# A change to a kernel

A Trainium2 kernel in raw Bass. Each change is traced through the code before it is run; then its result is given, and at the end why.

## The inputs

From the reference program:

~~~python
kernel_name = 'mk_adj_resnorm_d1_adj_r2_1de125'
_drawn_inputs = setup_inputs
def setup_inputs(seed: int=0):
    np.random.seed(seed)
    _w = jnp.asarray
    def _rec_inputs():
        import jax
        import jax.numpy as jnp
        _gk = jax.random.key(seed)
        x = -0.0005207 + 1.001 * jax.random.normal(jax.random.fold_in(_gk, 1), (2048, 256), jnp.float32)
        _a = jax.random.bernoulli(jax.random.fold_in(_gk, 2), 0.0078125, (2048, 2048))
        adj = _a.astype(jnp.int32)
        return (x, adj)
    x, adj = _rec_inputs()
    def _L0_gnn_setup():
        import jax, jax.numpy as jnp
        import numpy as np
        N = 2048
        STATE_DIM = 256
        OUTPUT_DIM = 256
        N_STEPS = 5
        W_STD = 0.02
        def _lin_params(key, out_dim, in_dim):
            W = jax.random.normal(key, (out_dim, in_dim), dtype=jnp.float32) * W_STD
            b = jnp.zeros((out_dim,), dtype=jnp.float32)
            return (W, b)
        key = jax.random.key(seed)
        ks = jax.random.split(key, 10)
        prop_state = jax.random.normal(ks[0], (N, STATE_DIM), dtype=jnp.float32)
        A = jax.random.randint(ks[1], (N, N), 0, 2, dtype=jnp.int64)
        in_W, in_b = _lin_params(ks[2], STATE_DIM, STATE_DIM)
        out_W, out_b = _lin_params(ks[3], STATE_DIM, STATE_DIM)
        r_W, r_b = _lin_params(ks[4], STATE_DIM, 3 * STATE_DIM)
        z_W, z_b = _lin_params(ks[5], STATE_DIM, 3 * STATE_DIM)
        h_W, h_b = _lin_params(ks[6], STATE_DIM, 3 * STATE_DIM)
        o1_W, o1_b = _lin_params(ks[7], STATE_DIM, STATE_DIM)
        o2_W, o2_b = _lin_params(ks[8], OUTPUT_DIM, STATE_DIM)
        return {'prop_state': prop_state, 'A': A, 'in_W': in_W, 'in_b': in_b, 'out_W': out_W, 'out_b': out_b, 'r_W': r_W, 'r_b': r_b, 'z_W': z_W, 'z_b': z_b, 'h_W': h_W, 'h_b': h_b, 'o1_W': o1_W, 'o1_b': o1_b, 'o2_W': o2_W, 'o2_b': o2_b}
    _L0_gnn_all = _L0_gnn_setup()
    _L0_gnn_in = {k: v for k, v in _L0_gnn_all.items() if k in ('in_W', 'in_b', 'out_W', 'out_b', 'r_W', 'r_b', 'z_W', 'z_b', 'h_W', 'h_b', 'o1_W', 'o1_b', 'o2_W', 'o2_b')}
    del _L0_gnn_all
    return {'x': x, 'adj': adj, 'L0_gnn_in_W': _L0_gnn_in['in_W'], 'L0_gnn_in_b': _L0_gnn_in['in_b'], 'L0_gnn_out_W': _L0_gnn_in['out_W'], 'L0_gnn_out_b': _L0_gnn_in['out_b'], 'L0_gnn_r_W': _L0_gnn_in['r_W'], 'L0_gnn_r_b': _L0_gnn_in['r_b'], 'L0_gnn_z_W': _L0_gnn_in['z_W'], 'L0_gnn_z_b': _L0_gnn_in['z_b'], 'L0_gnn_h_W': _L0_gnn_in['h_W'], 'L0_gnn_h_b': _L0_gnn_in['h_b'], 'L0_gnn_o1_W': _L0_gnn_in['o1_W'], 'L0_gnn_o1_b': _L0_gnn_in['o1_b'], 'L0_gnn_o2_W': _L0_gnn_in['o2_W'], 'L0_gnn_o2_b': _L0_gnn_in['o2_b']}
def setup_inputs(seed=0):
    import zlib
    import numpy as np
    out = dict(_drawn_inputs(seed))
    spreads = {'L0_gnn_in_b': (0.0, 0.1),
     'L0_gnn_out_b': (0.0, 0.1),
     'L0_gnn_r_b': (0.0, 0.8),
     'L0_gnn_z_b': (0.0, 0.8),
     'L0_gnn_h_b': (0.0, 0.797),
     'L0_gnn_o1_b': (0.0, 0.1),
     'L0_gnn_o2_b': (0.0, 0.1)}
    factors = {'L0_gnn_r_W': 8.0}
    for name, (base, spread) in spreads.items():
        noise = np.random.default_rng([zlib.crc32(name.encode()), seed]).standard_normal(out[name].shape)
        drawn = base * np.exp(spread * noise) if base else spread * noise
        out[name] = jnp.asarray(drawn.astype(out[name].dtype))
    for name, factor in factors.items():
        out[name] = (out[name] * factor).astype(out[name].dtype)
    return out
~~~

## The kernel

This version passes the check below. Parts that the changes do not touch are left out, as marked.

~~~python
import concourse.bass as bass
from concourse import mybir
from contextlib import ExitStack
F32 = mybir.dt.float32
F16 = mybir.dt.float16
F8 = mybir.dt.float8e4
I32 = mybir.dt.int32
U32 = mybir.dt.uint32
ACT = mybir.ActivationFunctionType
ALU = mybir.AluOpType
AX = mybir.AxisListType.X
RMAX = bass.bass_isa.ReduceOp.max
RADD = bass.bass_isa.ReduceOp.add
P = 128
N = 2048
D = 256
STEPS = 5
FT = D // P
JT = N // P
CW = 512
CH = N // CW
JC = CW // P
KT = 3 * FT
GD = 3 * D
GT = GD // P
STG = 3
JQ = JT - 2
PAIRS = JT // 2
LAST = STEPS - 1
# ... lines 30 to 35 left out
PASSES = ((0, 0), (0, 1), (1, 0))
X11, X12, X22, XS1, XS2, XS3, XS4 = range(7)
M11, M21, M22, MT1, MT2, MT3, MT4 = range(7)
NX = 7
Y11, Y21, Y22, YT1, YT2, YT3, YT4 = range(7)
# ... lines 41 to 46 stand in the diff
GATE_JOBS = len(TJOBS) - RING_A
def gnn_program(nc, x, x_t, adj, adj_t, io_w, gate_w, o_w, bias, o2_b, out):
    ctx = ExitStack()
    with ctx:
        def sb(name, shape, dt):
            return ctx.enter_context(nc.sbuf_tensor(name, shape, dt))
        def sem(name):
            return ctx.enter_context(nc.semaphore(name))
# ... lines 55 to 57 left out
        half = JT * N // 4
        areg = sb("areg", [P, 2 * half], F32)
        a8 = areg[:, 0:half].bitcast(F8).rearrange("p (j n) -> p j n", j=JT)
        at8 = areg[:, half:].bitcast(F8).rearrange("p (j n) -> p j n", j=JT)
# ... lines 62 to 66 left out
        tg_words = PAIRS * NX * CW // 4
# ... lines 68 to 83 left out
        sop_words = sb("sop_words", [P, NX * CW], F32)
        sop = sop_words[:, :].bitcast(F16).rearrange("p (o s n) -> p o s n", o=NX, s=2)
        split = sop_words[:, 0:4 * CW].bitcast(F16).rearrange("p (c s f n) -> p c s f n", c=2, s=2, f=FT)
        wss = sb("wss", [P, 4, 2, GD // 2], F16)
        w16 = sb("w16", [P, KT, 2, GD], F16)
        o16 = sb("o16", [P, FT, 2, 2 * D], F16)
        pq_words = sb("pq_words", [P, CH * 2 * FT * CW], F32)
        pq = pq_words[:, :].bitcast(F16).rearrange("p (c q s n) -> p c q s n", c=CH, q=2 * FT, s=2)
        slot_words = 2 * FT * CW
        gw = pq_words[:, 0:KT * GD].rearrange("p (k m) -> p k m", k=KT)
        fold = pq_words[:, KT * GD:KT * GD + 2 * FT * GD].rearrange("p (k m) -> p k m", k=2 * FT)
        hid = pq_words[:, 0:FT * CW].rearrange("p (k n) -> p k n", k=FT)
        hid16 = pq_words[:, FT * CW:slot_words].bitcast(F16).rearrange("p (k s n) -> p k s n", k=FT, s=2)
# ... lines 97 to 102 stand in the diff
            .rearrange("p (d i s m) -> p d i s m", d=2, i=4, s=2)
        degd = [w.bitcast(F16).rearrange("p (d n) -> p d n", d=2)
                for w in (pq_words[:, ws_at + 4 * GD:ws_at + 4 * GD + CW], areg[:, tg_words:tg_words + CW])]
        deg_words = sb("deg_words", [P, 2 * N // 2], F32)
        deg = deg_words[:, :].bitcast(F16).rearrange("p (d n) -> p d n", d=2)
# ... lines 108 to 111 left out
        xsum_a = diag_words[:, :]
        tmp = sb("tmp", [P, STG * N], F32)
        stage = tmp[:, :].bitcast(I32).rearrange("p (s n) -> p s n", s=STG)
        r_buf = tmp[:, 0:2 * CW].rearrange("p (f n) -> p f n", f=FT)
        z_buf = tmp[:, 2 * CW:4 * CW].rearrange("p (f n) -> p f n", f=FT)
# ... lines 117 to 123 stand in the diff
        turn_slots = [w.bitcast(F16) for w in (pq_words[:, 0:NX * 2 * P], tmp[:, 8 * CW:8 * CW + NX * 2 * P])]
        diag = [w.bitcast(F16).rearrange("p (j m) -> p j m", j=JT) for w in (diag_words[:, :], tmp[:, 6 * CW:8 * CW])]
        ident = sb("ident", [P, P], F16)
        ones = sb("ones", [P, P], F16)
        bias_sb = sb("bias_sb", [P, 12], F32)
        degc = sb("degc", [P, 2, JT], F32)
        vdeg = sb("vdeg", [P, 2, GT], F32)
# ... lines 131 to 137 left out
        PX, SIG, PW, OMG, OMGP, UG, UO1, UO2, OM1, OM2, T0, T1, SIGX = [scal[:, i:i + 1] for i in range(13)]
        bank = [ctx.enter_context(nc.psum_tensor(f"bank{i}", [P, CW], F32)) for i in range(8)]
        bank_a, bank_b, bank_c, bank_e, bank_f = bank[0], bank[1], bank[2], bank[3], bank[7]
        gate_bank = bank[4:7]
        pair_banks = ((bank[4], bank[5], bank[6], bank_b), (bank_c, bank_a, bank_e, bank_f),
# ... lines 143 to 169 left out
        s_yh, s_yl = sem("s_yh"), sem("s_yl")
        s_wsum, s_wfull, s_wsh, s_wsl, s_gdeg = [sem(n) for n in ("s_wsum", "s_wfull", "s_wsh", "s_wsl", "s_gdeg")]
        s_gp1, s_gp6, s_gp5, s_gp7 = [sem(f"s_gprod{i}") for i in (1, 6, 5, 7)]
        s_gs1, s_gu, s_g12, s_gv, s_g22 = [sem(n) for n in ("s_gs1", "s_gu", "s_g12", "s_gv", "s_g22")]
        s_g21 = sem("s_g21")
# ... lines 175 to 181 stand in the diff
        s_sfull, s_ssum, s_ssh, s_ssl = [sem(n) for n in ("s_sfull", "s_ssum", "s_ssh", "s_ssl")]
        s_turn = [[sem(f"s_turn{f}{b}") for b in range(2)] for f in range(2)]
        s_xs, s_xc, s_xh, s_xl = sem("s_xs"), sem("s_xc"), sem("s_xh"), sem("s_xl")
        s_o1, s_hid, s_hh, s_hl = sem("s_o1"), sem("s_hid"), sem("s_hh"), sem("s_hl")
        s_o2, s_y, s_ln, s_norm = sem("s_o2"), sem("s_y"), sem("s_ln"), sem("s_norm")
# ... lines 187 to 191 left out
        def cols(c):
            return slice(c * CW, (c + 1) * CW)
        def feat(f):
            return slice(f * P, (f + 1) * P)
# ... lines 196 to 199 left out
        def y_order(t, g):
            if g == 0:
                return "y11", "y22", "t1", "t3", "t2", "y21", "t4"
            return ("y22", "t3", "y11", "t1", "t2", "y21", "t4") if paired(t, g) else ("y22", "y12", "y11", "y21")
        def y_before(t, g):
            return sum(len(y_order(i // 4 + 1, i % 4)) for i in range(4 * (t - 1) + g))
        def y_done(t, g, name):
            return y_before(t, g) + y_order(t, g).index(name) + 1
# ... lines 208 to 211 left out
        def y_sum_at(g, name):
            return {"t1": sum_b if g == 0 else sum_v, "t2": sum_a if g == 0 else sum_b,
                    "t3": sum_v if g == 0 else sum_a, "t4": sum_1, "y22": sum_1, "y12": sum_v, "y21": sum_u}[name]
        def pair_unit(t, p, gate):
            return 3 * (2 * (t - 1) + p) + gate
        def pair_at(t, p):
# ... lines 218 to 223 stand in the diff
                return FT * n + f + 1
            return FT * (n - c % 2) + PAIR_ORDER[2].index(PAIR_TILES.index((f, c % 2))) + 1
        def pair_term(p, gate, i, d):
            return ((deg[:, d, cols(2 * p)], vdeg[:, d, FT * gate:FT * gate + 1]),
                    (degd[p][:, d, :], vdif[:, d, 0, gate:gate + 1]),
# ... lines 229 to 277 left out
        block = ctx.enter_context(nc.Block())
        @block.sync
        def _(sp):
# ... lines 281 to 291 left out
            def load_rows(k):
                src = adj if k < JT else adj_t
# ... lines 294 to 332 left out
            def turn_rows(t):
                for n, f in turn_parts(t):
# ... lines 335 to 343 left out
                    src = turn_slots[turn_slot(n)][:, bs.start * P:bs.stop * P]
# ... lines 345 to 363 left out
            def load_rest(c):
                if c >= 2:
                    sp.wait_ge(s_out[c % 2], 32)
                sp.dma_start(y[:, c % 2, :, :], x_v[:, c * JC:(c + 1) * JC, :]).then_inc(s_xr[c % 2], 16)
            for t in range(1, STEPS):
# ... lines 369 to 377 stand in the diff
                    turn_rows(t)
            store_rows(sp, 0)
            load_rest(2)
            store_rows(sp, 1)
            load_rest(3)
# ... lines 383 to 386 left out
        @block.gpsimd
        def _(pool):
# ... lines 389 to 416 left out
            for c in range(CH):
                pool.wait_ge(s_xr[c % 2], 16 * (c // 2 + 1))
                for j in range(JC):
                    last = nc.gpsimd.tensor_tensor(y[:, c % 2, j, :], y[:, c % 2, j, :], b2_all, ALU.add)
                last.then_inc(s_xb, 1)
        @block.scalar
        def _(act):
            def fold_out(d):
                act.wait_ge(s_fold, d + 1)
                for k in range(FT):
                    nc.scalar.copy(fold[:, FT * d + k, 0:CW], bank[FT * d + k][:, :])
                    last = nc.scalar.copy(fold[:, FT * d + k, CW:GD], bank[4 + d][:, k * D:(k + 1) * D])
                last.then_inc(s_fev, 1)
# ... lines 430 to 461 left out
            def state_hi(t, p):
                act.wait_ge(s_new, FT * (CH * (t - 1) + 2 * p + 2))
                act.wait_ge(s_gate, GT * pair_at(t, p))
# ... lines 465 to 467 left out
                act.wait_ge(s_ts, 4 * pair_index(t, p) + 4)
                nc.scalar.activation(sop[:, YT1:, 0, :], state_sums_at, ACT.Identity, scale=SIGX).then_inc(s_soph, 1)
# ... lines 470 to 472 left out
            def rows_hi(n, f):
# ... lines 474 to 477 left out
                if f == 0:
# ... lines 479 to 484 left out
                    nc.scalar.activation(turn[:, 0:4 * P], new[:, 0, :], ACT.Identity, scale=SIGX).then_inc(s_xh, 1)
# ... lines 486 to 493 left out
            def gate_act(n, gi):
                dst = (r_buf, z_buf, h_buf)[gi // FT]
                act.wait_ge(s_gate, GT * n + gi + 1)
                if gi < 2 * FT:
                    need(act, s_new, FT * n if n > CH and n % CH == 2 else FT * n + gi % FT - 1)
                nc.scalar.activation(dst[:, gi % FT, :], gate_bank[gi % 3][:, :],
                                     ACT.Tanh if gi >= 2 * FT else ACT.Sigmoid,
                                     bias=bias_sb[:, 4 + gi:5 + gi], scale=UG).then_inc(s_act, 1)
            def reset_hi(n, f):
                act.wait_ge(s_rs, FT * n + f + 1)
                nc.scalar.activation(rs16[:, 0, f, :], r_buf[:, f, :], ACT.Identity, scale=SIGX).then_inc(s_rsh, 1)
            def seed(n, c, gi):
# ... lines 506 to 510 left out
                nc.scalar.activation(gate_bank[gi % 3][:, :], deg[:, 0, cols(c)], ACT.Identity,
                                     scale=vdeg[:, 0, gi:gi + 1]).then_inc(s_c0, 1)
# ... lines 513 to 545 left out
            def head_act(c):
                for m in range(FT):
                    act.wait_ge(s_o1, FT * c + m + 1)
                    nc.scalar.activation(hid[:, m, :], hidden_bank(c, m)[:, :], ACT.Tanh,
                                         bias=bias_sb[:, 10 + m:11 + m], scale=UO1).then_inc(s_hid, 1)
            def copy_p1(t, g):
                act.wait_ge(s_p1, 4 * (t - 1) + g + 1)
                need(act, s_yl, y_before(t, g))
                if g == 2:
                    act.wait_ge(s_new, FT * pair_at(t, 0) + 1)
                if g == 0 and t > 1:
                    act.wait_ge(s_new, FT * pair_at(t - 1, 1) + 1)
                nc.scalar.copy(sum_1, bank_a[:, :]).then_inc(s_sum1, 1)
            def y_hi(t, g, name):
# ... lines 560 to 576 left out
                src = bank_a[:, :] if name == "y11" else y_sum_at(g, name)
# ... lines 578 to 580 left out
                act.wait_ge(s_gate, GT * (CH * t + (0 if g < 2 else 2)))
                if paired(t, g) and g % 2 and name == y_order(t, g)[0]:
                    act.wait_ge(s_sopl, 2 * pair_index(t, g // 2) + 2)
                nc.scalar.activation(y_dst(t, g, name)[:, 0, :], src, ACT.Copy, scale=PSC).then_inc(s_yh, 1)
# ... lines 585 to 610 left out
            def pair_seed(t, p, gate, s):
                n = pair_at(t, p)
                if gate == 0:
                    act.wait_ge(s_act, GT * n)
# ... lines 615 to 620 left out
                else:
                    act.wait_ge(s_rs, FT * n + PAIR_ORDER[0].index(s) + 1)
                row, scale = pair_term(p, gate, s, 0)
                nc.scalar.activation(pair_banks[gate][s][:, :], row, ACT.Identity, scale=scale).then_inc(s_c0, 1)
            def pair_copy(t, p, gate):
                unit = pair_unit(t, p, gate)
                act.wait_ge(s_gp1, unit + 1)
                if gate == 0:
                    act.wait_ge(s_yl, y_done(t, 2 * p + 1, "t3"))
                need(act, s_g22, unit)
                nc.scalar.copy(sum_a, pair_banks[gate][0][:, :]).then_inc(s_gs1, 1)
            def pair_base_21(t, p, gate):
                act.wait_ge(s_gv, pair_unit(t, p, gate) + 1)
                nc.scalar.copy(pair_banks[gate][3][:, :], sum_a).then_inc(s_g21, 1)
            def pair_act(t, p, gate, i):
                n, s = pair_at(t, p), PAIR_ORDER[gate][i]
                gi = FT * gate + PAIR_TILES[s][0]
                slot = pair_banks[gate][s][:, :]
                act.wait_ge(s_gate, GT * n + 4 * gate + i + 1)
                if gate < 2 and s == 2:
                    act.wait_ge(s_g22, pair_unit(t, p, gate) + 1)
                if gate == 2 and i == 3:
# ... lines 643 to 666 stand in the diff
                for i in range(4):
                    pair_act(t, p, 1, i)
                pair_copy(t, p, 2)
                pair_base_21(t, p, 2)
                pair_act(t, p, 2, 0)
                pair_act(t, p, 2, 1)
                if p == 1:
                    rows_hi(CH * t + 2, 0)
                pair_act(t, p, 2, 2)
                pair_act(t, p, 2, 3)
# ... lines 677 to 741 left out
        def _(dve):
# ... lines 743 to 747 left out
            for c in range(CH):
                dve.wait_ge(s_x[c], 16)
                last = nc.vector.tensor_reduce(mx[:, 8 + c:9 + c], x_nat[:, c * JC:(c + 1) * JC, :],
# ... lines 751 to 789 left out
            def split_raw(done, dst, src, scale):
                nc.vector.tensor_scalar(dst[0], src, scale, None, ALU.mult).then_inc(s_wh, 1)
                dve.wait_ge(s_wh, done)
                nc.vector.scalar_tensor_tensor(dst[1], src, scale, dst[0], ALU.mult, ALU.subtract).then_inc(s_wl, 1)
            split_raw(1, [w16[:, 0:2 * FT, i, :] for i in range(2)], fold, OMGP)
            split_raw(2, [w16[:, 2 * FT:, i, :] for i in range(2)], gw[:, 2 * FT:, :], OMG)
            def matrix_sum(i, which):
                d, m = TJOBS[i]
                words = ring_a[:, i % 3, :] if i < RING_A else ring_b[:, (i - RING_A) % 2, :]
                t1, t2, t3, t4 = [words.bitcast(F8).rearrange("p (h s n) -> p h s n", h=2, s=4)[:, :, s, :]
# ... lines 800 to 811 left out
                if which == 2:
                    dve.wait_ge(s_tc, 2 * i + 1)
                    nc.vector.tensor_tensor(t2, odd[:, :, 1, :], t1, ALU.subtract, saturate=False).then_inc(s_tc, 1)
                if which == 4:
                    dve.wait_ge(s_tc, 2 * i + 2)
                    nc.vector.tensor_tensor(t4, odd[:, :, 0, :], t2, ALU.subtract, saturate=False).then_inc(s_t, 1)
# ... lines 818 to 827 left out
            def make_diag(d):
                dve.wait_ge(s_cast, JT if d == 0 else 2 * JT)
                for j in range(JT):
                    last = nc.vector.tensor_scalar(diag[d][:, j, :], ident[:, :], degc[:, d, j:j + 1], None, ALU.mult)
                last.then_inc(s_diag, 1)
# ... lines 833 to 836 left out
            for d in range(2):
                for m in range(GT):
                    part = v_part[:, d, feat(m)]
                    last = nc.vector.scalar_tensor_tensor(part, v_sum[:, d, feat(m)], 1.0, ident[:, :],
                                                          ALU.mult, ALU.mult, accum_out=vdeg[:, d, m:m + 1])
            last.then_inc(s_vdeg, 1)
# ... lines 843 to 901 left out
            def row_sums(n):
# ... lines 903 to 905 left out
                b11, b12, b21, b22 = b[0][:, 0], b[0][:, 1], b[1][:, 0], b[1][:, 1]
                sums = row_sum_words(n).rearrange("p (i m n) -> p i m n", i=4, m=2)
                s1, s2, s3, s4 = [sums[:, i] for i in range(4)]
                dve.wait_ge(s_new, max(state_done(at, 0), state_done(at, 1)))
                if n >= CH and n % CH == CH - 1:
                    dve.wait_ge(s_g22, pair_unit(n // CH, 1, 2) + 1)
# ... lines 912 to 916 left out
                nc.vector.tensor_tensor(s1, b21, b22, ALU.add).then_inc(s_xc, 1)
                nc.vector.tensor_tensor(s3, b11, b21, ALU.subtract)
                dve.wait_ge(s_xc, 2 * n + 1)
                nc.vector.tensor_tensor(s2, s1, b11, ALU.subtract).then_inc(s_xc, 1)
                dve.wait_ge(s_xc, 2 * n + 2)
                nc.vector.tensor_tensor(s4, b12, s2, ALU.subtract).then_inc(s_xs, 1)
            def degree_part(n, c, gi):
                slot = gate_bank[gi % 3][:, :]
                dve.wait_ge(s_c0, GT * n + gi + 1)
                nc.vector.scalar_tensor_tensor(slot, deg[:, 1, cols(c)], vdeg[:, 1, gi:gi + 1], slot,
                                               ALU.mult, ALU.add).then_inc(s_c1, 1)
            def reset_part(n, c, f):
                k = FT * n + f + 1
                dve.wait_ge(s_act, GT * n + f + 1)
# ... lines 931 to 942 stand in the diff
                k = FT * n + f + 1
                dve.wait_ge(s_act, GT * n + 4 + f + 1)
                nc.vector.tensor_tensor(z_buf[:, f, :], z_buf[:, f, :], h_buf[:, f, :], ALU.mult).then_inc(s_zh, 1)
                dve.wait_ge(s_zh, k)
# ... lines 947 to 1049 left out
            def aggregate(js):
                for j in js:
                    last = nc.vector.bn_aggr(ln_mv[:, j, :], ln_st[:, j, :])
# ... lines 1053 to 1082 left out
            def sums_u(t, g):
# ... lines 1084 to 1087 left out
                if g == 2:
                    dve.wait_ge(s_new, FT * pair_at(t, 0) + 4)
                if g == 0 and t > 1:
                    dve.wait_ge(s_new, FT * pair_at(t - 1, 1) + 4)
                nc.vector.tensor_tensor(sum_u, bank_b[:, :], sum_1, ALU.add).then_inc(s_sumu, 1)
            def sums_v(t, g):
# ... lines 1094 to 1096 left out
                nc.vector.tensor_tensor(sum_v, bank_e[:, :], sum_u, ALU.add).then_inc(s_u4, 1)
            def y_sum(t, g, name):
                at = 4 * (t - 1) + g
                if name == "y22":
                    dve.wait_ge(s_p7, at + 1)
                    dve.wait_ge(s_u4, at + 1)
                    nc.vector.tensor_tensor(sum_1, bank_f[:, :], sum_v, ALU.add).then_inc(s_y22, 1)
                elif name == "y12":
                    dve.wait_ge(s_p3, at + 1)
                    dve.wait_ge(s_y22, at + 1)
                    nc.vector.tensor_tensor(sum_v, bank_c[:, :], sum_v, ALU.add).then_inc(s_y12, 1)
                elif name == "y21":
                    dve.wait_ge(s_p4, at + 1)
                    dve.wait_ge(s_u4, at + 1)
                    nc.vector.tensor_tensor(sum_u, bank_f[:, :], sum_u, ALU.add).then_inc(s_y21, 1)
                elif name == "t3":
# ... lines 1113 to 1115 left out
                    nc.vector.tensor_tensor(y_sum_at(g, "t3"), sum_1, sum_v, ALU.subtract).then_inc(s_d3, 1)
                elif name == "t1":
# ... lines 1118 to 1123 left out
                    nc.vector.tensor_tensor(y_sum_at(g, "t1"), sum_v, bank_a[:, :], ALU.subtract).then_inc(s_d1, 1)
                elif name == "t2":
                    dve.wait_ge(s_d1, at + 1)
                    nc.vector.tensor_tensor(y_sum_at(g, "t2"), sum_1, y_sum_at(g, "t1"), ALU.subtract) \
                        .then_inc(s_d2, 1)
                else:
                    dve.wait_ge(s_y21, at + 1)
                    dve.wait_ge(s_d2, at + 1)
                    dve.wait_ge(s_yl, y_done(t, g, "y22"))
                    nc.vector.tensor_tensor(sum_1, sum_u, y_sum_at(g, "t2"), ALU.subtract).then_inc(s_d4, 1)
            def y_lo(t, g, name):
                rows = y_dst(t, g, name)
                src = bank_a[:, :] if name == "y11" else y_sum_at(g, name)
# ... lines 1137 to 1139 left out
            def state_sums(t, p):
                first = 4 * pair_index(t, p)
                b11, b21 = [state_t[:, f, cols(2 * p)] for f in range(FT)]
                b12, b22 = [state_t[:, f, cols(2 * p + 1)] for f in range(FT)]
                t1, t2, t3, t4 = [state_sums_at[:, i, :] for i in range(4)]
                dve.wait_ge(s_new, FT * (CH * (t - 1) + 2 * p + 2))
                dve.wait_ge(s_gate, GT * pair_at(t, p))
# ... lines 1147 to 1149 left out
                nc.vector.tensor_tensor(t1, b12, b11, ALU.subtract).then_inc(s_ts, 1)
                nc.vector.tensor_tensor(t3, b22, b12, ALU.subtract).then_inc(s_ts, 1)
                dve.wait_ge(s_ts, first + 1)
                nc.vector.tensor_tensor(t2, b22, t1, ALU.subtract).then_inc(s_ts, 1)
                dve.wait_ge(s_ts, first + 3)
                nc.vector.tensor_tensor(t4, b21, t2, ALU.subtract).then_inc(s_ts, 1)
            def state_lo(t, p):
                dve.wait_ge(s_soph, 2 * pair_index(t, p) + 1)
# ... lines 1158 to 1161 left out
                dve.wait_ge(s_soph, 2 * pair_index(t, p) + 2)
# ... lines 1163 to 1181 left out
            def weight_full(d):
                k = FT * (1 - d)
                if d == 0:
                    dve.wait_ge(s_gate, GT * CH)
# ... lines 1186 to 1271 left out
            def pair_degree(t, p, gate, s):
                slot = pair_banks[gate][s][:, :]
                row, scale = pair_term(p, gate, s, 1)
                dve.wait_ge(s_c0, GT * pair_at(t, p) + 4 * gate + s + 1)
                nc.vector.scalar_tensor_tensor(slot, row, scale, slot, ALU.mult, ALU.add).then_inc(s_c1, 1)
            def pair_sum_u(t, p, gate):
                unit, slots = pair_unit(t, p, gate), pair_banks[gate]
                dve.wait_ge(s_gp6, unit + 1)
                dve.wait_ge(s_gs1, unit + 1)
                if gate == 0:
                    dve.wait_ge(s_d4, 4 * (t - 1) + 2 * p + 2)
                nc.vector.tensor_tensor(sum_b, slots[1][:, :], sum_a, ALU.add).then_inc(s_gu, 1)
            def pair_sum_12(t, p, gate):
                unit, slots = pair_unit(t, p, gate), pair_banks[gate]
                dve.wait_ge(s_gp5, unit + 1)
                dve.wait_ge(s_gu, unit + 1)
                nc.vector.tensor_tensor(slots[1][:, :], slots[2][:, :], sum_b, ALU.add).then_inc(s_g12, 1)
            def pair_sum_22(t, p, gate):
                unit, slots = pair_unit(t, p, gate), pair_banks[gate]
                dve.wait_ge(s_gp7, unit + 1)
                nc.vector.tensor_tensor(sum_a, slots[3][:, :], sum_b, ALU.add).then_inc(s_gv, 1)
                dve.wait_ge(s_gv, unit + 1)
                nc.vector.tensor_tensor(slots[2][:, :], slots[2][:, :], sum_a, ALU.add).then_inc(s_g22, 1)
            def pair_reset(t, p, i):
                s = PAIR_ORDER[0][i]
                f, c = PAIR_TILES[s]
# ... lines 1298 to 1314 stand in the diff
            def pair_update(t, p, i):
                n, s = pair_at(t, p), PAIR_ORDER[2][i]
                f, c = PAIR_TILES[s]
                z, h = pair_banks[1][s][:, :], h_pair[s]
                dve.wait_ge(s_act, GT * n + 8 + i + 1)
# ... lines 1320 to 1322 left out
                nc.vector.tensor_tensor(state_t[:, f, cols(2 * p + c)], h, r_pair[:, s, :], ALU.subtract) \
                    .then_inc(s_new, 1)
            def pair_gates(t, p):
                pair_sum_u(t, p, 0)
                y_lo(t, 2 * p + 1, "t4")
                pair_sum_12(t, p, 0)
# ... lines 1329 to 1350 stand in the diff
                    rows_lo(CH * t + 2, 0)
                    row_sums(CH * t + 2)
                pair_update(t, p, 2)
                pair_update(t, p, 3)
# ... lines 1355 to 1409 left out
        def _(pe):
            for d in range(2):
# ... lines 1412 to 1414 left out
                for (dst, k, lo, hi), ct in order:
                    pe.wait_ge(s_gwp[FT * d + ct], 32)
                    last = nc.tensor.matmul(dst, iow[:, FT * d + ct, feat(k)], gw[:, FT * d + ct, lo:hi],
                                            start=ct == 0, stop=ct == FT - 1)
                last.then_inc(s_fold, 1)
# ... lines 1420 to 1433 left out
            for c in range(CH):
                for f in range(FT):
                    for j in range(JQ, JT):
                        for part in range(2):
                            last = adj_mm(bank[2 * c + f], a8, j, part, f, c)
                    last.then_inc(s_q0, 1)
# ... lines 1440 to 1460 left out
            for c in range(CH):
                for f in range(FT):
                    for j in range(JQ, JT):
                        for part in range(2):
                            last = adj_mm(bank[p0_bank(c, f)], at8, j, part, f, c)
                    last.then_inc(s_p0, 1)
                    if c >= CH - 2 and f == 0:
                        spread_degrees(c - (CH - 2))
            def product(dst, at, xo, mo, pairs, first=True, final=True):
                pe.wait_ge(s_place[mo], 16 * (at + 1))
                for m in pairs:
                    for part in range(2):
                        last = nc.tensor.matmul(dst[:, :], xop[:, m // 2, operand_block(xo, part, m % 2), :],
# ... lines 1474 to 1476 left out
                                                skip_group_check=True)
                return last
            every = range(PAIRS)
            def group(t, g):
# ... lines 1481 to 1483 left out
                else:
                    if paired(t, g - 1):
                        pe.wait_ge(s_d1, at)
                    pe.wait_ge(s_yl, y_done(t, g - 1, "y11"))
                product(bank_a, at, X11, M11, every).then_inc(s_p1, 1)
                pe.wait_ge(s_sumu, at)
                if g == 2:
                    pe.wait_ge(s_act, GT * pair_at(t, 0) + 12)
# ... lines 1492 to 1509 left out
                product(bank_a, at, X12, M21, every, first=False).then_inc(s_p2, 1)
                pe.wait_ge(s_y22, at + 1)
                product(bank_f, at, X22, MT4, every, first=False).then_inc(s_p4, 1)
            def first_group(t):
# ... lines 1514 to 1521 left out
                if t > 1:
                    pe.wait_ge(s_act, GT * pair_at(t - 1, 1) + 12)
# ... lines 1524 to 1534 left out
                product(bank_a, at, X11, M11, late, first=False).then_inc(s_p1, 1)
                product(bank_f, at, XS3, MT3, early[-2:], first=False, final=False)
                pe.wait_ge(s_sum1, at + 1)
                product(bank_a, at, X12, M21, every, first=False).then_inc(s_p2, 1)
                wait_turned(pe, 1, n)
                product(bank_b, at, XS2, MT2, late, first=False).then_inc(s_p6, 1)
                product(bank_e, at, XS1, MT1, late, first=False).then_inc(s_p5, 1)
                product(bank_f, at, XS3, MT3, late, first=False).then_inc(s_p7, 1)
                product(bank_c, at, XS4, M22, late, first=False).then_inc(s_p3, 1)
                pe.wait_ge(s_y22, at + 1)
                product(bank_f, at, X22, MT4, every, first=False).then_inc(s_p4, 1)
# ... lines 1546 to 1553 left out
            def gate_tile(t, c, gi):
                n = CH * t + c
                dst = gate_bank[gi % 3]
                adj_k = [2, 3, 0, 1] if t > 0 else [0, 1, 2, 3]
                state_k = [4, 5]
                order = state_k + adj_k if gi < 2 * FT else adj_k + state_k
                pe.wait_ge(s_c1, GT * n + gi + 1)
                for i, k in enumerate(order):
                    if k < 2 * FT and gi == 0:
                        ready(t, c, k)
# ... lines 1564 to 1570 stand in the diff
                        elif gi < 2 * FT:
                            rhs = split[:, c % 2, xp, k - 2 * FT, :]
                        else:
                            rhs = rs16[:, xp, k - 2 * FT, :]
                        last = nc.tensor.matmul(dst[:, :], w16[:, k, wp, feat(gi)], rhs, start=False,
                                                stop=i == KT - 1 and (wp, xp) == PASSES[-1],
                                                skip_group_check=True)
                last.then_inc(s_gate, 1)
            def pair_product(t, p, gate, dst, name, weights, final=False):
                if gate < 2:
                    if gate == 0:
                        pe.wait_ge(s_sopl, 2 * pair_index(t, p) + (1 if name in ("y11", "y21", "y22") else 2))
                        if t == 1:
                            pe.wait_ge(s_ssl, 1)
                    for wp, xp in PASSES:
                        nc.tensor.matmul(dst[:, :], weights(2, wp), sop[:, Y_PLACE[name], xp, :], start=False,
                                         stop=False, skip_group_check=True)
                for d in range(2):
                    if gate == 0:
                        pe.wait_ge(s_yl, y_done(t, 2 * p + d, name))
                        if t == 1 and name in ("y22", "t1", "t2", "t3"):
# ... lines 1592 to 1609 stand in the diff
                def block(f, k):
                    return lambda d, wp: w16[:, (FT * (1 - d) if d < 2 else 2 * FT) + k, wp, feat(FT * gate + f)]
                def block_sum(i):
                    return lambda d, wp: (ws[:, d] if d < 2 else wss)[:, i - 1, wp, feat(gate)]
                pe.wait_ge(s_c1, seeds + 1)
                pair_product(t, p, gate, slots[0], "y11", block(0, 0)).then_inc(s_gp1, 1)
                pe.wait_ge(s_c1, seeds + 2)
                pair_product(t, p, gate, slots[1], "t2", block_sum(2)).then_inc(s_gp6, 1)
                pe.wait_ge(s_c1, seeds + 3)
# ... lines 1619 to 1639 stand in the diff
                        pair_product(t, p, gate, slots[0], "y21", block(0, 1), final=True).then_inc(s_gate, 1)
                    elif s == 1:
                        pe.wait_ge(s_g12, unit + 1)
                        pair_product(t, p, gate, slots[1], "y22", block_sum(4), final=True).then_inc(s_gate, 2)
                    elif s == 3:
                        pe.wait_ge(s_g21, unit + 1)
                        pair_product(t, p, gate, slots[3], "t4", block(1, 1), final=True).then_inc(s_gate, 1)
            def head_hidden(c):
# ... lines 1648 to 1651 left out
                for k in range(FT):
                    if c == CH - 1:
                        pe.wait_ge(s_finl, k + 1)
                    for m in range(FT):
                        for wp, xp in PASSES:
                            last = nc.tensor.matmul(hidden_bank(c, m)[:, :], o16[:, k, wp, feat(m)],
# ... lines 1658 to 1660 left out
                                                    skip_group_check=True)
                        if k == FT - 1:
                            last.then_inc(s_o1, 1)
            def head_out(c):
# ... lines 1665 to 1668 left out
                for group in groups:
                    for j, k in group:
                        if j == 0:
                            pe.wait_ge(s_hl, FT * c + k + 1)
                        for wp, xp in PASSES:
                            last = nc.tensor.matmul(head_rows(c, j), hid16[:, k, xp, j * P:(j + 1) * P],
# ... lines 1675 to 1678 left out
                                                    skip_group_check=True)
                        if k == FT - 1 and (c == CH - 1 or j % 2):
                            last.then_inc(s_o2, 1)
# ... lines 1682 to 1733 left out
~~~

## The check

Each version is built for the chip and then run in the instruction-level simulator with its race detector on. The run must end, and the outputs must be finite and agree with the reference within bounds. A version can fail by a data race, a semaphore race, a deadlock, NaN or inf, wrong values, a read of memory that it has not written, or a refusal by the build. The simulator fills memory that was never written with NaN and refuses most reads of bytes that still belong to an earlier tile. The race detector takes semaphore waits and drains, with what follows from them, as order. Queue order serves between TensorE's matmuls and transposes, except in the row-tile case below; on another engine it does not order a compute instruction's write after an earlier compute instruction's read, whatever the distance. It also counts as data races, when nothing orders them, two engines on one PSUM bank and 32-partition quadrant, reads included; two matmuls from different row tiles of one tiling mode into one bank and quadrant; and two Pool instructions in which different Q7 cores both read or both write the same 16 partitions, the cores being counted from each operand's start partition. A wait on an engine's compute instruction covers its earlier compute instructions. Most reads of SBUF or PSUM bytes last written under another tensor's name are refused, padding included.

## Change 1, to the kernel above

~~~diff
--- before.py
+++ after.py
@@ -41,6 +41,7 @@
 Y_PLACE = {"y11": Y11, "y21": Y21, "y22": Y22, "t1": YT1, "t2": YT2, "t3": YT3, "t4": YT4}
 PAIR_TILES = ((0, 0), (0, 1), (1, 1), (1, 0))
 PAIR_ORDER = ((0, 1, 2, 3), (1, 2, 0, 3), (1, 2, 0, 3))
+RS_ORDER = ("y11", "y22", "t12", "t3", "y21", "t4")
 TURN_ORDER = {False: (0, 1, 2, 3), True: (0, 1, 3, 2)}
 TJOBS = [(d, m) for d in range(2) for m in range(PAIRS)]
 RING_A = 11
@@ -97,6 +98,7 @@
         sum_1, sum_u, sum_v, sum_a, sum_b = [pq_words[:, slot_words + i * CW:slot_words + (i + 1) * CW]
                                              for i in range(5)]
         h_pair = (sum_v, sum_1, sum_u, sum_u)
+        rs_sums_12 = pq_words[:, slot_words:slot_words + 2 * CW].rearrange("p (i n) -> p i n", i=2)
         xsum_b = pq_words[:, slot_words + 3 * CW:slot_words + 5 * CW]
         ws_at = slot_words + 5 * CW
         ws = pq_words[:, ws_at:ws_at + 4 * GD].bitcast(F16) \
@@ -117,7 +119,11 @@
         h_buf = tmp[:, 4 * CW:6 * CW].rearrange("p (f n) -> p f n", f=FT)
         rs16 = tmp[:, 6 * CW:8 * CW].bitcast(F16).rearrange("p (s f n) -> p s f n", s=2, f=FT)
         r_pair = tmp[:, 0:4 * CW].rearrange("p (i n) -> p i n", i=4)
-        rs_pair = tmp[:, 4 * CW:8 * CW].bitcast(F16).rearrange("p (c s f n) -> p c s f n", c=2, s=2, f=FT)
+        rs_block = tmp[:, 4 * CW:8 * CW].bitcast(F16).rearrange("p (o s n) -> p o s n", o=4, s=2)
+        rs_t12 = areg[:, half + tg_words:].bitcast(F16).rearrange("p (o s n) -> p o s n", o=2, s=2)
+        rs_t3 = areg[:, tg_words + CW:half].bitcast(F16).rearrange("p (s n) -> p s n", s=2)
+        rs_at = {"y11": rs_block[:, 0], "y22": rs_block[:, 1], "y21": rs_block[:, 2], "t4": rs_block[:, 3],
+                 "t1": rs_t12[:, 0], "t2": rs_t12[:, 1], "t3": rs_t3}
         w_full = tmp[:, 0:2 * GD].rearrange("p (k m) -> p k m", k=FT)
         w_sums = tmp[:, 2 * GD:4 * GD].rearrange("p (i m) -> p i m", i=4)
         ring_b = tmp[:, 8 * CW:12 * CW].rearrange("p (r w) -> p r w", r=2)
@@ -175,7 +181,7 @@
         s_gate = sem("s_gate")
         s_c0, s_c1 = sem("s_c0"), sem("s_c1")
         s_act = sem("s_act")
-        s_rs, s_rsh, s_rsl = sem("s_rs"), sem("s_rsh"), sem("s_rsl")
+        s_rs, s_rt, s_rsh, s_rsl = sem("s_rs"), sem("s_rt"), sem("s_rsh"), sem("s_rsl")
         s_keep, s_zh, s_new = sem("s_keep"), sem("s_zh"), sem("s_new")
         s_sph, s_spl = sem("s_sph"), sem("s_spl")
         s_ts, s_soph, s_sopl = sem("s_ts"), sem("s_soph"), sem("s_sopl")
@@ -218,6 +224,12 @@
             return CH * t + 2 * p
         def pair_index(t, p):
             return 2 * (t - 1) + p
+        def rs_before(n):
+            t, c = n // CH, n % CH
+            if t == 0:
+                return FT * n
+            pairs = 2 * (t - 1) + (1 if c >= 2 else 0)
+            return FT * CH + len(RS_ORDER) * pairs + (FT * (c - 2) if t == LAST and c > 2 else 0)
         def state_done(n, f):
             t, c = n // CH, n % CH
             if t == 0 or t == LAST and c >= 2:
@@ -369,9 +381,11 @@
                 if t == LAST:
                     sp.wait_ge(s_xl, 2 * CH * LAST)
                     sp.dma_start(b2_all, o2_b.partition_broadcast(P)).then_inc(s_b2, 16)
-                    load_rest(0)
-                    load_rest(1)
                 for at in range(4 * (t - 1) + 1, 4 * t + 1):
+                    if at == 4 * LAST - 1:
+                        sp.wait_ge(s_gate, GT * (CH * LAST + 2))
+                        load_rest(0)
+                        load_rest(1)
                     if at < 4 * LAST:
                         load_group(at)
                 if t < LAST:
@@ -643,24 +657,38 @@
                     act.wait_ge(s_new, FT * n + 2)
                 nc.scalar.activation(h_pair[s] if gate == 2 else slot, slot, ACT.Tanh if gate == 2 else ACT.Sigmoid,
                                      bias=bias_sb[:, 4 + gi:5 + gi], scale=UG).then_inc(s_act, 1)
-            def pair_reset_hi(t, p, i):
-                s = PAIR_ORDER[0][i]
-                f, c = PAIR_TILES[s]
-                act.wait_ge(s_rs, FT * pair_at(t, p) + i + 1)
-                nc.scalar.activation(rs_pair[:, c, 0, f, :], r_pair[:, s, :], ACT.Identity, scale=SIGX) \
-                    .then_inc(s_rsh, 1)
+            def pair_reset_hi(t, p, name):
+                n, sums = pair_at(t, p), 4 * pair_index(t, p)
+                if name in ("y11", "y22", "y21"):
+                    tile = {"y11": 0, "y22": 2, "y21": 3}[name]
+                    act.wait_ge(s_rs, FT * n + tile + 1)
+                    src, dst = r_pair[:, tile, :], rs_at[name][:, 0, :]
+                elif name == "t12":
+                    act.wait_ge(s_rt, sums + 3)
+                    src, dst = rs_sums_12, rs_t12[:, :, 0, :]
+                elif name == "t3":
+                    act.wait_ge(s_rt, sums + 2)
+                    src, dst = sum_v, rs_t3[:, 0, :]
+                else:
+                    act.wait_ge(s_rt, sums + 4)
+                    src, dst = r_pair[:, 1, :], rs_at["t4"][:, 0, :]
+                nc.scalar.activation(dst, src, ACT.Identity, scale=SIGX).then_inc(s_rsh, 1)
             def pair_gates(t, p):
                 pair_seed(t, p, 1, 0)
                 pair_base_21(t, p, 0)
                 for s in range(1, 4):
                     pair_seed(t, p, 1, s)
-                for i in range(3):
+                pair_act(t, p, 0, 0)
+                pair_reset_hi(t, p, "y11")
+                for i in range(1, 4):
                     pair_act(t, p, 0, i)
-                    pair_reset_hi(t, p, i)
-                pair_act(t, p, 0, 3)
                 pair_copy(t, p, 1)
-                pair_reset_hi(t, p, 3)
+                pair_reset_hi(t, p, "y22")
+                pair_reset_hi(t, p, "t12")
+                pair_reset_hi(t, p, "t3")
+                pair_reset_hi(t, p, "y21")
                 pair_seed(t, p, 2, 0)
+                pair_reset_hi(t, p, "t4")
                 pair_base_21(t, p, 1)
                 for s in range(1, 4):
                     pair_seed(t, p, 2, s)
@@ -931,12 +959,12 @@
                 nc.vector.tensor_tensor(r_buf[:, f, :], r_buf[:, f, :], state_t[:, f, cols(c)], ALU.mult) \
                     .then_inc(s_rs, 1)
             def reset_lo(n, f):
-                dve.wait_ge(s_rsh, FT * n + f + 1)
+                dve.wait_ge(s_rsh, rs_before(n) + f + 1)
                 nc.vector.scalar_tensor_tensor(rs16[:, 1, f, :], r_buf[:, f, :], SIGX, rs16[:, 0, f, :],
                                                ALU.mult, ALU.subtract).then_inc(s_rsl, 1)
             def keep_part(n, c, f):
                 dve.wait_ge(s_act, GT * n + 2 + f + 1)
-                dve.wait_ge(s_rsl, FT * n + f + 1)
+                dve.wait_ge(s_rsl, rs_before(n) + f + 1)
                 nc.vector.scalar_tensor_tensor(r_buf[:, f, :], z_buf[:, f, :], 1.0, state_t[:, f, cols(c)],
                                                ALU.subtract, ALU.mult).then_inc(s_keep, 1)
             def update(n, c, f):
@@ -1298,17 +1326,36 @@
                 dve.wait_ge(s_act, GT * pair_at(t, p) + i + 1)
                 nc.vector.tensor_tensor(r_pair[:, s, :], pair_banks[0][s][:, :], state_t[:, f, cols(2 * p + c)],
                                         ALU.mult).then_inc(s_rs, 1)
-            def pair_reset_lo(t, p, i):
-                s = PAIR_ORDER[0][i]
-                f, c = PAIR_TILES[s]
-                dve.wait_ge(s_rsh, FT * pair_at(t, p) + i + 1)
-                nc.vector.scalar_tensor_tensor(rs_pair[:, c, 1, f, :], r_pair[:, s, :], SIGX, rs_pair[:, c, 0, f, :],
-                                               ALU.mult, ALU.subtract).then_inc(s_rsl, 1)
+            def pair_reset_sum(t, p, name):
+                n, first = pair_at(t, p), 4 * pair_index(t, p)
+                b11, b12, b22, b21 = [r_pair[:, i, :] for i in range(4)]
+                if name == "t1":
+                    dve.wait_ge(s_rs, FT * n + 2)
+                    nc.vector.tensor_tensor(sum_1, b12, b11, ALU.subtract).then_inc(s_rt, 1)
+                elif name == "t3":
+                    dve.wait_ge(s_rs, FT * n + 3)
+                    nc.vector.tensor_tensor(sum_v, b22, b12, ALU.subtract).then_inc(s_rt, 1)
+                elif name == "t2":
+                    dve.wait_ge(s_rt, first + 1)
+                    nc.vector.tensor_tensor(sum_u, b22, sum_1, ALU.subtract).then_inc(s_rt, 1)
+                else:
+                    dve.wait_ge(s_rs, FT * n + 4)
+                    dve.wait_ge(s_rt, first + 3)
+                    nc.vector.tensor_tensor(b12, b21, sum_u, ALU.subtract).then_inc(s_rt, 1)
+            def pair_reset_lo(t, p, name):
+                dve.wait_ge(s_rsh, rs_before(pair_at(t, p)) + RS_ORDER.index(name) + 1)
+                if name == "t12":
+                    src, hi, lo = rs_sums_12, rs_t12[:, :, 0, :], rs_t12[:, :, 1, :]
+                else:
+                    src = {"y11": r_pair[:, 0, :], "y22": r_pair[:, 2, :], "y21": r_pair[:, 3, :],
+                           "t3": sum_v, "t4": r_pair[:, 1, :]}[name]
+                    hi, lo = rs_at[name][:, 0, :], rs_at[name][:, 1, :]
+                nc.vector.scalar_tensor_tensor(lo, src, SIGX, hi, ALU.mult, ALU.subtract).then_inc(s_rsl, 1)
             def pair_keep(t, p, i):
                 n, s = pair_at(t, p), PAIR_ORDER[1][i]
                 f, c = PAIR_TILES[s]
                 dve.wait_ge(s_act, GT * n + 4 + i + 1)
-                dve.wait_ge(s_rsl, FT * n + 4)
+                dve.wait_ge(s_rsl, rs_before(n) + len(RS_ORDER))
                 nc.vector.scalar_tensor_tensor(r_pair[:, s, :], pair_banks[1][s][:, :], 1.0,
                                                state_t[:, f, cols(2 * p + c)], ALU.subtract, ALU.mult) \
                     .then_inc(s_keep, 1)
@@ -1329,22 +1376,34 @@
                 pair_sum_22(t, p, 0)
                 for s in range(4):
                     pair_degree(t, p, 1, s)
-                for i in range(3):
-                    pair_reset(t, p, i)
-                    pair_reset_lo(t, p, i)
+                pair_reset(t, p, 0)
+                pair_reset_lo(t, p, "y11")
+                pair_reset(t, p, 1)
+                pair_reset_sum(t, p, "t1")
+                pair_reset(t, p, 2)
+                pair_reset_sum(t, p, "t3")
+                pair_reset_sum(t, p, "t2")
                 pair_reset(t, p, 3)
                 pair_sum_u(t, p, 1)
-                pair_reset_lo(t, p, 3)
                 pair_sum_12(t, p, 1)
+                pair_reset_lo(t, p, "y22")
+                pair_reset_sum(t, p, "t4")
+                pair_sum_22(t, p, 1)
+                pair_reset_lo(t, p, "t12")
                 pair_degree(t, p, 2, 0)
-                pair_sum_22(t, p, 1)
-                for s in range(1, 4):
-                    pair_degree(t, p, 2, s)
-                for i in range(4):
-                    pair_keep(t, p, i)
+                pair_reset_lo(t, p, "t3")
+                pair_degree(t, p, 2, 1)
+                pair_reset_lo(t, p, "y21")
+                pair_degree(t, p, 2, 2)
+                pair_reset_lo(t, p, "t4")
+                pair_degree(t, p, 2, 3)
+                pair_keep(t, p, 0)
                 pair_sum_u(t, p, 2)
+                pair_keep(t, p, 1)
                 pair_sum_12(t, p, 2)
+                pair_keep(t, p, 2)
                 pair_sum_22(t, p, 2)
+                pair_keep(t, p, 3)
                 pair_update(t, p, 0)
                 pair_update(t, p, 1)
                 if p == 1:
@@ -1564,7 +1623,7 @@
                     if k >= 2 * FT and gi == 0:
                         pe.wait_ge(s_spl, split_at(t, c) + 1)
                     if k >= 2 * FT and gi == 2 * FT:
-                        pe.wait_ge(s_rsl, FT * n + k - 2 * FT + 1)
+                        pe.wait_ge(s_rsl, rs_before(n) + k - 2 * FT + 1)
                     for wp, xp in PASSES:
                         if k < 2 * FT:
                             rhs = pq_rows(t, c, k)[:, xp, :]
@@ -1592,18 +1651,16 @@
                             pe.wait_ge(s_wsl, d + 1)
                     for wp, xp in PASSES:
                         last = nc.tensor.matmul(dst[:, :], weights(d, wp), yop[:, d, Y_PLACE[name], xp, :],
-                                                start=False, stop=final and d == 1 and (wp, xp) == PASSES[-1],
+                                                start=False,
+                                                stop=final and gate < 2 and d == 1 and (wp, xp) == PASSES[-1],
                                                 skip_group_check=True)
+                if gate == 2:
+                    half_name = "t12" if name in ("t1", "t2") else name
+                    pe.wait_ge(s_rsl, rs_before(pair_at(t, p)) + RS_ORDER.index(half_name) + 1)
+                    for wp, xp in PASSES:
+                        last = nc.tensor.matmul(dst[:, :], weights(2, wp), rs_at[name][:, xp, :], start=False,
+                                                stop=final and (wp, xp) == PASSES[-1], skip_group_check=True)
                 return last
-            def pair_state(t, p, s):
-                f, c = PAIR_TILES[s]
-                pe.wait_ge(s_rsl, FT * pair_at(t, p) + 4)
-                for k in range(FT):
-                    for wp, xp in PASSES:
-                        last = nc.tensor.matmul(pair_banks[2][s][:, :], w16[:, 2 * FT + k, wp, feat(2 * FT + f)],
-                                                rs_pair[:, c, xp, k, :], start=False,
-                                                stop=k == FT - 1 and (wp, xp) == PASSES[-1], skip_group_check=True)
-                last.then_inc(s_gate, 1)
             def pair_gate(t, p, gate):
                 unit, seeds = pair_unit(t, p, gate), GT * pair_at(t, p) + 4 * gate
                 slots = pair_banks[gate]
@@ -1619,21 +1676,6 @@
                 pair_product(t, p, gate, slots[2], "t1", block_sum(1)).then_inc(s_gp5, 1)
                 pe.wait_ge(s_c1, seeds + 4)
                 pair_product(t, p, gate, slots[3], "t3", block_sum(3)).then_inc(s_gp7, 1)
-                if gate == 2:
-                    for s in PAIR_ORDER[gate]:
-                        if s == 0:
-                            pe.wait_ge(s_gs1, unit + 1)
-                            pair_product(t, p, gate, slots[0], "y21", block(0, 1))
-                        elif s == 1:
-                            pe.wait_ge(s_g12, unit + 1)
-                            pair_product(t, p, gate, slots[1], "y22", block_sum(4))
-                        elif s == 2:
-                            pe.wait_ge(s_g22, unit + 1)
-                        else:
-                            pe.wait_ge(s_g21, unit + 1)
-                            pair_product(t, p, gate, slots[3], "t4", block(1, 1))
-                        pair_state(t, p, s)
-                    return
                 for s in PAIR_ORDER[gate]:
                     if s == 0:
                         pe.wait_ge(s_gs1, unit + 1)
~~~

### Trace

1. Hunks in order.
 - `RS_ORDER`: six names for the reset operands.
 - `rs_sums_12`: `sum_1` and `sum_u` as one view.
 - `rs_pair` gives way to `rs_block` (tmp 4CW:8CW), `rs_t12` and `rs_t3` (tails of `areg`), and `rs_at`.
 - New semaphore `s_rt`; new count `rs_before(n)` for `s_rsh`/`s_rsl`.
 - SP: `load_rest(0)` and `load_rest(1)` move behind a wait on `s_gate`.
 - ACT: `pair_reset_hi` goes by name and `pair_gates` is reordered.
 - DVE: solo waits are rebased; `pair_reset_sum` and the named `pair_reset_lo` are added; `pair_keep` is rebased; `pair_gates` is reordered.
 - PE: solo wait rebased; `pair_product` adds reset matmuls for gate 2; `pair_state` and the gate-2 branch of `pair_gate` are removed, and with them a wait on `s_g22`.

2. Sizes. `half` = 16*2048/4 = 8192 words and `tg_words` = 8*7*512/4 = 7168. `rs_t12` covers words 15360 to 16384: 1024 words, 2048 fp16 = 2*2*512. `rs_t3` covers 7680 to 8192: 512 words, 1024 fp16 = 2*512. `degd[1]` holds 7168 to 7680, so it is disjoint. `rs_block` has 2048 words = 4096 fp16 = 4*2*512. The shapes fit. Whether `y` lies over the `areg` tails is in omitted lines.

3. Counts. Does `rs_before` match the increments? Step t=0 has four solo columns with two each: 8 = `FT * CH`. For n=4, pairs=0 gives 8; n=6 gives 14; n=16 gives 8+36 = 44; n=18 gives 8+42 = 50; n=19 gives 52. Each pair has six `reset_hi` and six `reset_lo`: y11, y22, t12, t3, y21, t4, in that order on both engines. The counts agree.

4. `s_rt`. DVE issues t1, t3, t2, t4, giving first+1 to first+4. ACT waits sums+3 for t12 (t2 done, t1 earlier), +2 for t3 and +4 for t4. t2 itself waits first+1, and t4 waits `s_rs` 4 and first+3. These match.

5. Overwrites. Can t1 overwrite `sum_1` while `y_lo(..., "t4")` still reads it? t1 waits `s_rs` at FT*n+2, an increment of a later DVE instruction, and that covers the earlier read. t4 overwrites `b12` = `r_pair[:, 1, :]`, read by t1 and t3; the wait on first+3 covers both. `pair_keep` overwrites `r_pair` after `s_rsl` reaches all six, and each `reset_lo` has waited for its `reset_hi`, so ACT's reads are over. ACT's tanh writes into `sum_1`, `sum_v` and `sum_u` follow gate-2 `s_gate` increments. y22 is issued on PE after the t2 and t3 products, which waited for t12 and t3. Those reads close.

6. Deadlock in a pair. ACT: act 0, hi y11, acts 1 to 3, copy(1), hi y22, t12, t3, y21, seed(2,0), hi t4, base_21(1). DVE: reset 3 needs act 4; `sum_u`(1) needs copy(1); `sum_12`(1) needs gp5 from PE; lo y22 needs hi y22, which ACT reaches without DVE; t4 then frees hi t4; `sum_22`(1) precedes lo t12 and frees base_21(1). PE's gate-2 y11 waits only for `s_rsl` +1, and all six come before DVE's `pair_sum_u(t, p, 2)`. No cycle appears in the printed lines.

7. SP. For t=4 `at` runs 13 to 16. Before group 15 SP waits `s_gate` >= 6*18 = 108, the end of pair (4,0). That pair reads groups 12 and 13, both issued before. Group g=2 on PE waits `s_act` GT*16+12 of that same pair, so the pair's gates precede it and do not need group 15. The wait is satisfiable.

8. The gate-2 tail on PE. The removed branch ran `PAIR_ORDER[2]` = (1, 2, 0, 3), and for s == 2 it did `pe.wait_ge(s_g22, unit + 1)` and then `pair_state`, incrementing `s_gate` by 1. Gate 2 now takes the common loop: s == 1 waits `s_g12`, runs y22 with `.then_inc(s_gate, 2)`; no s == 2 branch is there. The total stays 1+2+1 = 4, so the counts hold. But the second increment now announces slot 2 although PE has not waited for `s_g22`.

9. Who completes slot 2? DVE's `pair_sum_22`: `nc.vector.tensor_tensor(slots[2][:, :], slots[2][:, :], sum_a, ALU.add).then_inc(s_g22, 1)`. Who reads it? ACT's `pair_act(t, p, 2, 1)` with s = `PAIR_ORDER[2][1]` = 2. Its waits are `s_gate` >= GT*n + 10 and, printed and unchanged, `if gate < 2 and s == 2: act.wait_ge(s_g22, ...)`. For gate 2 this condition is false. The next condition needs i == 3.

10. Does another path order them? For pair (1,0), n=4 and unit 2. ACT before this point ran `pair_base_21(t, p, 2)`, waiting `s_gv` 3. That increment belongs to the `sum_a` write just before the slot-2 add, so it does not cover the add. `pair_act(2, 0)` waits `s_gate` 33; the y22 increment brings 34 as well. PE reached y22 through `s_g12` 3 and `s_rsl` 10, both from DVE instructions issued before `sum_22`. None of the printed waits carries `s_g22` 3. ACT had waited for `s_g22` only for gates 0 and 1, up to 2.

11. Is it one bank? `slots[2]` is `pair_banks[2][2]`, a full 128-partition fp32 bank, written by DVE and read by ACT. The Trainium skill's PSUM page says an access by two different engines to one bank and quadrant must be kept apart by a semaphore. y22's nine matmuls may usually outlast the DVE add, but nothing makes them do so; if ACT came first it would apply tanh to an incomplete sum. The later `pair_update` waits on `s_act`, which does not protect this read.

12. Weighing. Counts, sizes and wait cycles close. The deletion of the PE wait on `s_g22`, with the ACT guard still limited to `gate < 2`, leaves a DVE write and an ACT read of one PSUM bank unordered in the first pair, on every schedule. A happens-before race detector should report this before any value comparison. The forecast is a data race on gate 2's slot 2.

Verdict before the run: it fails with a data race (chance of passing: 4 in 100).

### Result

The version failed with a data race.

~~~text
PsumBankConflict: PSUM bank conflict (core 0): Activation READ(bank6) and the earlier DVE WRITE(bank6) both use PSUM bank 6, partitions 0-31, and nothing orders them: the earlier instruction is DVE instruction #392 and engine Activation is only synchronized with DVE instructions through #391.
Prior Instruction I-2796 : DVE TensorTensor wait:S[s_gv]>=3 out=[dt.float32@bank6_set:[[512, 128], [1, 512]]] in=[dt.float32@bank6_set:[[512, 128], [1, 512]], dt.float32@pq_words_set+3584:[[8192, 128], [1, 512]]] op=AluOpType.add  update:S[s_g22]++1
Current Instruction I-972 : ACT Activation wait:S[s_gate]>=34 out=[dt.float32@pq_words_set+2560:[[8192, 128], [1, 512]]] in=[dt.float32@bank6_set:[[512, 128], [1, 512]], dt.float32@bias_sb_set+9:[[12, 128], [1, 1]], dt.float32@scal_set+5:[[13, 128], [1, 1]], 0] func=ActivationFunctionType.Tanh  update:S[s_act]++1
~~~

## Trying a fix

Steps 8 to 10 found this: DVE #392, the slot-2 add on bank6, signals `s_g22`, while Activation waits only `s_gate` >= 34 and is ordered through #391, the `s_gv` write. The `s_g22` wait must reach the gate-2 tanh, so the `gate < 2` limit goes.

~~~diff
--- before.py
+++ after.py
@@ -652,5 +652,5 @@
                 slot = pair_banks[gate][s][:, :]
                 act.wait_ge(s_gate, GT * n + 4 * gate + i + 1)
-                if gate < 2 and s == 2:
+                if s == 2:
                     act.wait_ge(s_g22, pair_unit(t, p, gate) + 1)
                 if gate == 2 and i == 3:
~~~

With `s_g22` >= 3 awaited in pair (1,0), the tanh read of bank6 follows the add, and likewise in later pairs. No cycle forms: `pair_sum_22(t, p, 2)` needs gate-2 products, the copy, and only gate-1 activations, all ahead of this wait. No count or space changes. The remaining risk is a second fault on the `areg` tails or where `y` lies, which rests on left-out lines; a pass is likely. Chance of passing: 88 in 100.

The patched version passed the check.

The run confirms that the wait on `s_g22` orders the tanh after the slot-2 add. It cures the fault and gives up no overlap the add allows; the patched version was not run on a chip. The forecast's "only gate-1 activations" is false: `pair_reset` also waits for gate-0 activations, and `pair_degree` for ACT's seeds, though all precede the new wait. The risk at `y` was marked as resting on left-out lines.

## Why change 1 failed

The deciding rule, stated by the check and by the Trainium skill's PSUM page, is that two engines on one bank and quadrant need ordering. The page says the hardware does not arbitrate: overlap raises an error and can corrupt data. A chip is exposed too, depending on timing. Before the change PE itself waited for the add and only then ran `pair_state`, so the gate count that released ACT carried that order.

The trace in hindsight. Steps 8 to 10 decided it, and they hold.

Step 6 is false in "which ACT reaches without DVE": hi y22 waits `s_rs` at FT*n+3, 11 for n = 4, a DVE increment. It is also false in "gate-2 y11 waits only for `s_rsl` +1": `pe.wait_ge(s_c1, seeds + 1)` precedes it, 33 for that pair. DVE issues reset 2 and `pair_degree(t, p, 2, 0)` early enough, so no cycle follows from the printed lines.

The first result settles the slot-2 question. The patched version's pass supports the closed counts, deadlock checks and moved SP wait in simulation. Whether `y` overlaps the `areg` tails rested on left-out lines.

To carry over. When a PE phase that carried a wait on another engine's PSUM write is removed or merged into a multiple increment, check for each tile announced that its consumer is still ordered after the last write to that bank, by a wait of its own or through other waits; here that write signals `s_g22`. Check also the consumer guards that are written for only some gates.
